# A change to a kernel

A Trainium2 kernel in raw Bass. Each change is traced through the code before it is run; then its result is given, and at the end why.

## The kernel

This version passes the check below. Parts that the changes do not touch are left out, as marked.

~~~python
from contextlib import ExitStack
import concourse.bass as bass
from concourse import mybir
F32 = mybir.dt.float32
BF16 = mybir.dt.bfloat16
I32 = mybir.dt.int32
U8 = mybir.dt.uint8
ALU = mybir.AluOpType
ACT = mybir.ActivationFunctionType
AX = mybir.AxisListType.X
P = 128
KT = 128
BLK = 2 * KT
HW = 8
PARTS = 3
Q_TERM = (0, 1, 2, 0, 1, 0)
K_TERM = (0, 0, 0, 1, 1, 2)
MASK_ROW = len(Q_TERM) * HW
MAX_ROW = MASK_ROW + 1
ROWS = MAX_ROW + PARTS
HALF = 64
BIG = float(2.0 ** 100)
FLOOR = -1.0e9
def padded_keys(T):
    return -(-T // BLK) * BLK
def xattn_moe(nc, x, ctxT, mask, wqT, bq, wkT, bk, wvT, bv, woT, bo, gu, dn, wrT, rb, out, T):
    S, D = x.shape
    QT = S // P
    QC = S // 512
    TP = ctxT.shape[1]
    NB = TP // BLK
    NT = TP // KT
    H = D // HW
    NP = H // 2
    STAGES = NP + 2
    E, _, I2 = gu.shape
    I = I2 // 2
    ER = E - 1
    ICH = [(o, min(P, I - o)) for o in range(0, I, P)]
    NI = len(ICH)
    assert D == P and QC == 2 and QT == 8 and H == 16 and NI == 3 and E % 2 == 0
    k_scr = nc.dram_tensor("k_scr", (H, MAX_ROW, TP), BF16, kind="Internal").ap()
    v_scr = nc.dram_tensor("v_scr", (NT, KT, H * (HW + 1)), F32, kind="Internal").ap()
    q_scr = nc.dram_tensor("q_scr", (PARTS, D, S), BF16, kind="Internal").ap()
    m_scr = nc.dram_tensor("m_scr", (NP, PARTS, 2 * QT, P), BF16, kind="Internal").ap()
    with ExitStack() as ctx:
        def sb(name, shape, dt=F32):
            return ctx.enter_context(nc.sbuf_tensor(name, shape, dt))
        def sem(name):
            return ctx.enter_context(nc.semaphore(name))
        PS = ctx.enter_context(nc.psum_tensor("PS", [P, 8, 512], F32))
        SM = 4
        OB = 6
        x_sb = sb("x_sb", [P, QT, D])
        mask_sb = sb("mask_sb", [P, QT, TP], U8)
        mask_and = sb("mask_and", [P, TP // 4], I32)
        mask_or = sb("mask_or", [P, TP // 4], I32)
        flags_bf = sb("flags_bf", [P, 2, TP], BF16)
        o_sb = flags_bf[:, :, :].rearrange("p a k -> p (a k)")[:, 0:NP * 1024].bitcast(F32) \
            .rearrange("p (s q) -> p s q", s=NP)
        q_parts = flags_bf[:, 0, 0:PARTS * S].rearrange("p (j q) -> p j q", j=PARTS)
        m_ring = mask_and[:, 0:QT * KT].bitcast(BF16).rearrange("p (b t k) -> p b t k", b=2, t=QT)
        acc = mask_or[:, 0:S].bitcast(F32).rearrange("p (t d) -> p t d", t=QT)
        ctx_all = sb("ctx_all", [P, TP])
        prob = ctx_all[:, 0:4096].rearrange("p (b h q) -> p b h q", b=2, h=2)
        k_parts = sb("k_parts", [P, PARTS, TP], BF16)
        late = k_parts[:, :, :].rearrange("p j k -> p (j k)").bitcast(F32)
        sizes = (2 * NI * 512, 2 * 512, 2 * I2, 2 * NI * D)
# ... lines 69 to 73 left out
        q_st = sb("q_st", [P, NP, S], BF16)
        wq_sb = sb("wq_sb", [P, D])
        wk_sb = sb("wk_sb", [P, D])
# ... lines 77 to 79 left out
        bq_sb = sb("bq_sb", [P, 1])
        bk_sb = sb("bk_sb", [P, 1])
# ... lines 82 to 85 left out
        neg_ident = sb("neg_ident", [P, P], BF16)
        ones_f = sb("ones_f", [P, 1])
        ones_b = sb("ones_b", [P, 1], BF16)
# ... lines 89 to 106 left out
        csum = sb("csum", [P, 1])
        csum_b = sb("csum_b", [P, P])
        k_ring = sb("k_ring", [P, 2, 2, KT], BF16)
        v_ring = sb("v_ring", [P, 2, 2 * (HW + 1)])
        tile_max = sb("tile_max", [P, 2, 2 * QT])
# ... lines 112 to 119 left out
        w_all = sb("w_all", [P, E, QT])
        w_cur = sb("w_cur", [P, 2, QT])
        x_in = sem("x_in")
        mask_in = [sem(f"mask_in{t}") for t in range(QT)]
        ctx_in = sem("ctx_in")
        small_in = sem("small_in")
        consts = sem("consts")
        dve_step = sem("dve_step")
        act_step = sem("act_step")
        pe_step = sem("pe_step")
        csum_done = sem("csum_done")
        q_stored = sem("q_stored")
# ... lines 132 to 135 left out
        ctx_copied = sem("ctx_copied")
        k_mm = sem("k_mm")
        v_mm = sem("v_mm")
        k_split = sem("k_split")
# ... lines 140 to 145 left out
        sc_ready = sem("sc_ready")
        exp_done = sem("exp_done")
        sm_ready = sem("sm_ready")
        max_done = sem("max_done")
# ... lines 150 to 161 left out
        y_used = sem("y_used")
        out_done = sem("out_done")
        N_CONST = 13
        N_SMALL = 10
        def pair_slice(L):
            if L < 2:
                return slice(L, L + 3, 2), None, 0
            if L < NP:
                return slice(L - 2, L + 1, 2), 0, 1
            return slice(L - 4, L - 1, 2), 1, None
        V_XN1 = 8
        V_QPARTS = 13
        V_AND = 26
        V_OR = 28
        V_FLAG = 31
        V_MROW = 32
        V_CSUM = 42
        V_NORM = 49
        V_ATT = 56
        V_ATT_T = 57
        V_XN2 = 66
        V_XN2_T = 67
        V_GAP = 80
        def block_of(it, first):
            return nc.s_assert_within(it + first, 0, NB - 1, skip_runtime_bounds_check_because="it < NB - first")
        block = ctx.enter_context(nc.Block())
        @block.sync
        def _(sp):
            sp.sem_inc(v_stored, 16)
            sp.dma_start(x_sb[:, :, :], x.rearrange("(t p) d -> p t d", p=P)).then_inc(x_in, 16)
            for t in range(QT):
                sp.dma_start(mask_sb[:, t, :], mask[t * P:(t + 1) * P, :]).then_inc(mask_in[t], 16)
                if t == QT // 2 - 1:
                    sp.dma_start(ctx_all[:, :], ctxT).then_inc(ctx_in, 16)
            sp.wait_ge(dve_step, V_QPARTS)
            sp.dma_start(q_scr.rearrange("j r q -> r j q"), q_parts[:, :, :]).then_inc(q_stored, 16)
            sp.wait_ge(q_stored, 16)
# ... lines 199 to 206 left out
            sp.wait_ge(ctl_ready, 1)
            first = sp.value_load(ctl[0:1, 0:1], min_val=0, max_val=NB - 1)
            nblk = sp.value_load(ctl[0:1, 2:3], min_val=1, max_val=NB)
            with sp.Fori(0, nblk) as it:
                blk = block_of(it, first)
                sp.wait_ge(v_evac, it + 2)
                sp.dma_start(v_scr[bass.ds(blk * 2, 2), :, :].rearrange("t k n -> k t n"),
# ... lines 214 to 255 left out
        def _(pool):
            made = 0
            def const(ins):
                nonlocal made
                made += 1
                ins.then_inc(consts, 1)
# ... lines 262 to 281 left out
                r0 = h * HALF + MASK_ROW
                pool.dma_start(q_st[r0:r0 + 1 + PARTS, :, :],
                               q_rows[:, :].unsqueeze(1).to_broadcast([1 + PARTS, NP, S])).then_inc(q_rows_in, 16)
            pool.wait_ge(csum_done, 1)
            pool.wait_ge(ctl_ready, 1)
            first = pool.value_load(ctl[0:1, 0:1], min_val=0, max_val=NB - 1)
            mixed = pool.value_load(ctl[0:1, 1:2], min_val=0, max_val=1)
            nblk = pool.value_load(ctl[0:1, 2:3], min_val=1, max_val=NB)
            with pool.Fori(0, nblk) as it:
                blk = block_of(it, first)
                pool.wait_ge(v_mm, it + 1)
                nc.gpsimd.tensor_copy(ctx_blk[:, :], ctx_all[:, bass.ds(blk * BLK, BLK)]).then_inc(ctx_copied, 1)
            pool.wait_ge(k_stored, nblk * (16 * len(K_TERM)))
            pool.wait_ge(v_stored, nblk * 16 + 16)
# ... lines 296 to 317 left out
                            .then_inc(max_in, 16)
        @block.scalar
        def _(act):
            for dst, src in ((wq_sb[:, :], wqT), (bq_sb[:, :], bq), (wk_sb[:, :], wkT), (bk_sb[:, :], bk),
                             (wv_sb[:, :], wvT), (wo_sb[:, :], woT), (wr_sb[:, :], wrT),
                             (bv_sb[:, :], bv.to_broadcast([P, D])), (bo_sb[:, :], bo.to_broadcast([P, D])),
                             (rb_sb[:, :], rb.to_broadcast([P, ER]))):
# ... lines 325 to 328 left out
            def step(ins):
                nonlocal done
                done += 1
                ins.then_inc(act_step, 1)
            def std_dev(v_at):
                act.wait_ge(dve_step, v_at)
                step(nc.scalar.activation(st8[:, 3, :], st8[:, 2, :], ACT.Sqrt))
            std_dev(V_XN1 - 2)
            for c in range(QC):
                act.wait_ge(pe_step, c + 1)
                step(nc.scalar.activation(xnT[:, c * 512:(c + 1) * 512], PS[:, c, :], ACT.Copy))
            act.wait_ge(ctx_in, 16)
            nc.scalar.activation(ctx_all[:, :], ctx_all[:, :], ACT.Copy, accum_out=csum[:, :]).then_inc(csum_done, 1)
            act.wait_ge(dve_step, V_AND)
            act.wait_ge(q_stored, 16)
            step(nc.scalar.activation(flags_bf[:, 0, :], mask_and[:, :].bitcast(U8), ACT.Copy))
            act.wait_ge(ctl_ready, 1)
            nblk = act.value_load(ctl[0:1, 2:3], min_val=1, max_val=NB)
            act.wait_ge(consts, N_CONST)
# ... lines 348 to 350 left out
                nc.scalar.activation(v_blk[:, :, :, 0:HW],
                                     PS[:, 1, 0:2 * D].rearrange("p (t h w) -> p t h w", t=2, w=HW),
                                     ACT.Copy).then_inc(v_evac, 1)
            for L in range(2, STAGES):
                s = L - 2
                with act.Fori(0, nblk) as it:
                    g = act.snap(it + nblk * L)
                    e4 = act.snap((it + nblk * s) * 4)
                    for b in range(2):
                        act.wait_ge(tile_done, g * 2 + (b + 1))
                        for h in range(2):
                            act.wait_ge(sc_ready, e4 + (2 * b + h + 1))
                            nc.scalar.activation(prob[:, b, h, :],
                                                 PS[:, 2 * h:2 * h + 2, :].rearrange("p c q -> p (c q)"),
                                                 ACT.Exp).then_inc(exp_done, 1)
                act.wait_ge(tile_done, nblk * (2 * (L + 1)) + 2)
                nc.scalar.activation(o_sb[:, s, :], PS[:, OB + s % 2, :], ACT.Copy).then_inc(o_evac, 1)
# ... lines 368 to 371 left out
            step(nc.scalar.activation(xnT[:, 0:512], PS[:, 0, :], ACT.Copy))
            act.wait_ge(dve_step, V_GAP)
            step(nc.scalar.activation(rs[:, 3, :], rs[:, 2, :], ACT.Exp))
            assert done == 8, done
            with act.Fori(0, E // 2) as i:
                for b in range(2):
                    for c in range(QC):
# ... lines 379 to 384 left out
        def _(pe):
            done = 0
            def step(ins):
                nonlocal done
                done += 1
                ins.then_inc(pe_step, 1)
            def transpose_tiles(src, c, bank):
                for j in range(4):
                    last = nc.tensor.transpose(PS[:, bank, j * P:(j + 1) * P], src[:, 4 * c + j, :], ident[:, :])
                step(last)
# ... lines 395 to 397 left out
            pe.wait_ge(dve_step, V_XN1)
            for c in range(QC):
                transpose_tiles(tmp_b, c, c)
            pe.wait_ge(small_in, 16 * N_SMALL)
            for c in range(QC):
                pe.wait_ge(act_step, 2 + c)
                step(nc.tensor.matmul(PS[:, 2 + c, :], wq_sb[:, :], xnT[:, c * 512:(c + 1) * 512],
                                      start=True, stop=True))
            pe.wait_ge(act_step, 4)
            pe.wait_ge(dve_step, V_OR)
            with pe.Fori(0, NT) as t:
                for a in range(2):
                    nc.tensor.matmul(PS[:, 4, bass.ds(t + a * NT, 1)], flags_bf[:, a, bass.ds(t * KT, KT)],
                                     ones_b[:, :], start=True, stop=True)
            pe.drain().then_inc(pe_step, 1)
            done += 1
            pe.wait_ge(dve_step, V_FLAG)
            step(nc.tensor.transpose(PS[0:NT, 6, 0:P], flag[:, 0, :], ident[:, :]))
            step(nc.tensor.matmul(PS[0:1, 5, 0:2 * NT], ones_f[:, :], flag[:, 1:3, :].rearrange("p a t -> p (a t)"),
                                  start=True, stop=True))
            pe.wait_ge(ctl_ready, 1)
            mixed = pe.value_load(ctl[0:1, 1:2], min_val=0, max_val=1)
            nblk = pe.value_load(ctl[0:1, 2:3], min_val=1, max_val=NB)
            with pe.Fori(0, nblk) as it:
                pe.wait_ge(ctx_copied, it + 1)
                pe.wait_ge(k_split, it * 5 + 5)
                nc.tensor.matmul(PS[:, 0, 0:BLK], wk_sb[:, :], ctx_blk[:, :], start=True, stop=True) \
                    .then_inc(k_mm, 1)
                pe.wait_ge(v_evac, it + 1)
# ... lines 427 to 434 left out
            def attention_blocks(L, masked):
                _, exp_at, max_at = pair_slice(L)
                s = L - 2
                def head_scores(e4, b):
                    for h in range(2):
                        pe.wait_ge(exp_done, e4 + (2 * b + h + 1))
                        r = slice(h * HALF, h * HALF + ROWS)
                        for c in range(QC):
                            last = nc.tensor.matmul(PS[:, 2 * h + c, :], k_ring[r, b, exp_at, :],
                                                    q_st[r, s, c * 512:(c + 1) * 512],
                                                    start=True, stop=not masked)
                            if masked:
                                for j in range(4):
                                    last = nc.tensor.matmul(PS[:, 2 * h + c, j * P:(j + 1) * P],
                                                            m_ring[:, b, 4 * c + j, :], neg_ident[:, :],
                                                            start=False, stop=j == 3)
                        last.then_inc(sc_ready, 1)
                def max_units(u8, b, ends_tile):
                    for u in range(4):
                        g, h = divmod(u, 2)
                        pe.wait_ge(max_done, u8 + (4 * b + u + 1))
                        r = slice(h * HALF, h * HALF + ROWS)
                        for j in range(4):
                            t = 4 * g + j
                            last = nc.tensor.matmul(PS[:, SM + u % 2, j * KT:(j + 1) * KT],
                                                    q_st[r, L, t * P:(t + 1) * P], k_ring[r, b, max_at, :],
                                                    start=True, stop=not masked)
                            if masked:
                                last = nc.tensor.matmul(PS[:, SM + u % 2, j * KT:(j + 1) * KT],
                                                        neg_ident[:, :], m_ring[:, b, t, :],
                                                        start=False, stop=True)
                        last.then_inc(sm_ready, 1)
                    if ends_tile:
                        pe.wait_ge(sm_ready, u8 + (4 * b + 4))
                        pe.sem_inc(tile_done, 1)
                def weighted_values(e4, b):
                    pe.wait_ge(exp_done, e4 + (2 * b + 2 + 2))
                    for g in range(4):
                        h, c = divmod(g, 2)
                        last = nc.tensor.matmul(PS[32 * g:32 * g + HW + 1, OB + s % 2, :],
                                                v_ring[:, b, h * (HW + 1):(h + 1) * (HW + 1)],
                                                prob[:, b, h, c * 512:(c + 1) * 512],
                                                start=False, stop=True, skip_group_check=True)
                    last.then_inc(tile_done, 1)
                with pe.Fori(0, nblk) as it:
                    g = pe.snap(it + nblk * L)
                    u8 = pe.snap(g * 8)
                    if exp_at is not None:
                        e4 = pe.snap((it + nblk * s) * 4)
                    for b in range(2):
                        pe.wait_ge(ring_in[b], g * 48 + 48)
                        if masked:
                            pe.wait_ge(mask_tile, g * 2 + (b + 1))
                        if exp_at is not None:
                            head_scores(e4, b)
                            if b == 1:
                                weighted_values(e4, 0)
                        if max_at is not None:
                            max_units(u8, b, exp_at is None)
                    if exp_at is not None:
                        weighted_values(e4, 1)
            for L in range(STAGES):
                if L >= 2:
                    s = L - 2
# ... lines 499 to 512 left out
            pe.wait_ge(dve_step, V_ATT)
            for c in range(QC):
                transpose_tiles(tmp_a, c, c)
            pe.wait_ge(act_step, 5)
            pe.wait_ge(dve_step, V_ATT_T)
            for t in range(QT):
                last = nc.tensor.matmul(PS[:, 2 + t // 4, (t % 4) * P:(t % 4 + 1) * P], xnT[:, t * P:(t + 1) * P],
                                        wo_sb[:, :], start=True, stop=True)
            step(last)
            pe.wait_ge(dve_step, V_XN2)
            for c in range(QC):
                transpose_tiles(tmp_b, c, c)
            pe.wait_ge(act_step, 7)
            pe.wait_ge(dve_step, V_XN2_T)
            for t in range(QT):
                last = nc.tensor.matmul(PS[:, 6, t * ER:(t + 1) * ER], xnT[:, t * P:(t + 1) * P], wr_sb[:, :],
# ... lines 529 to 561 left out
        def _(dve):
            done = 0
            def step(ins, wait=True):
                nonlocal done
                done += 1
                ins.then_inc(dve_step, 1)
                if wait:
                    dve.wait_ge(dve_step, done)
            def per_tile(v):
                return v.unsqueeze(2).to_broadcast([P, QT, D])
            def mark(value):
                assert done == value, (done, value)
            def layernorm(src, root):
                step(nc.vector.tensor_reduce(st8[:, 0, :], src[:, :, :], AX, ALU.add))
                step(nc.vector.tensor_scalar(st8[:, 1, :], st8[:, 0, :], -1.0 / D, None, ALU.mult))
                step(nc.vector.tensor_tensor(tmp_b[:, :, :], src[:, :, :], per_tile(st8[:, 1, :]), ALU.add))
                step(nc.vector.tensor_tensor(tmp_a[:, :, :], tmp_b[:, :, :], tmp_b[:, :, :], ALU.mult))
                step(nc.vector.tensor_reduce(st8[:, 0, :], tmp_a[:, :, :], AX, ALU.add))
                step(nc.vector.tensor_scalar(st8[:, 2, :], st8[:, 0, :], 1.0 / D, 1e-5, ALU.mult, ALU.add))
                dve.wait_ge(act_step, root)
                step(nc.vector.reciprocal(st8[:, 4, :], st8[:, 3, :]))
                step(nc.vector.tensor_tensor(tmp_b[:, :, :], tmp_b[:, :, :], per_tile(st8[:, 4, :]), ALU.mult))
            dve.sem_inc(k_split, 5)
            dve.wait_ge(x_in, 16)
            layernorm(x_sb, 1)
            mark(V_XN1)
            dve.wait_ge(small_in, 16 * N_SMALL)
            dve.wait_ge(pe_step, 4)
            q32 = tmp_b[:, :, :].rearrange("p t d -> p (t d)")
            rest = tmp_a[:, :, :].rearrange("p t d -> p (t d)")
# ... lines 592 to 594 left out
            step(nc.vector.tensor_copy(q_parts[:, 1, :], rest))
            step(nc.vector.tensor_tensor(q_parts[:, 2, :], rest, q_parts[:, 1, :], ALU.subtract))
            mark(V_QPARTS)
            words = [mask_sb[:, t, :].bitcast(I32) for t in range(QT)]
            dve.wait_ge(mask_in[0], 16)
            for t in range(1, QT):
                dve.wait_ge(mask_in[t], 16)
                step(nc.vector.tensor_tensor(mask_and[:, :], words[0] if t == 1 else mask_and[:, :], words[t],
                                             ALU.bitwise_and))
                if t == QT - 1:
                    mark(V_AND)
                step(nc.vector.tensor_tensor(mask_or[:, :], words[0] if t == 1 else mask_or[:, :], words[t],
                                             ALU.bitwise_or))
            step(nc.vector.tensor_copy(flags_bf[:, 1, :], mask_or[:, :].bitcast(U8)))
            mark(V_OR)
            dve.wait_ge(pe_step, 5)
            step(nc.vector.tensor_scalar(flag[:, 0, :], PS[:, 4, 0:NT], P - 0.5, None, ALU.is_ge))
            step(nc.vector.tensor_scalar(flag[:, 1, :], flag[:, 0, :], -1.0, 1.0, ALU.mult, ALU.add))
# ... lines 613 to 626 left out
            step(nc.vector.tensor_reduce(row[:, 3, 0:1], row[:, 0, NB:2 * NB], AX, ALU.max))
            step(nc.vector.tensor_scalar(ctl[:, 2:3], row[:, 2, 0:1], -1.0, 1.0, ALU.mult, ALU.add))
            nc.vector.tensor_scalar(ctl[:, 1:2], row[:, 3, 0:1], 0.5, None, ALU.is_ge).then_inc(ctl_ready, 1)
            step(nc.vector.tensor_tensor(acc[:, :, :], x_sb[:, :, :],
                                         bo_sb[:, :].unsqueeze(1).to_broadcast([P, QT, D]), ALU.add))
            step(nc.vector.tensor_copy(e_rank_f[:, :], e_rank[:, :]))
            dve.wait_ge(csum_done, 1)
            step(nc.vector.tensor_copy(csum_b[:, :], csum[:, :].to_broadcast([P, P])))
            mark(V_CSUM)
            dve.wait_ge(ctl_ready, 1)
            first = dve.value_load(ctl[0:1, 0:1], min_val=0, max_val=NB - 1)
            nblk = dve.value_load(ctl[0:1, 2:3], min_val=1, max_val=NB)
# ... lines 639 to 657 left out
            for L in range(NP):
                if L:
                    nc.vector.memset(run_max[:, 0:2 * QT], FLOOR).then_inc(max_init, 1)
                dve.wait_ge(max_init, 2 + L)
                with dve.Fori(0, nblk) as it:
                    g = dve.snap(it + nblk * L)
                    u8 = dve.snap(g * 8)
                    dve.wait_ge(max_fold, g * 2 + 2)
                    for b in range(2):
                        for u in range(4):
                            qg, h = divmod(u, 2)
                            dve.wait_ge(sm_ready, u8 + (4 * b + u + 1))
                            n0 = h * QT + 4 * qg
                            nc.vector.tensor_reduce(tile_max[:, b, n0:n0 + 4],
                                                    PS[:, SM + u % 2, :].rearrange("p (t k) -> p t k", k=KT),
                                                    AX, ALU.max).then_inc(max_done, 1)
                    dve.wait_ge(max_done, u8 + 8 + 2)
                    nc.vector.tensor_tensor(tile_max[:, 0, :], tile_max[:, 0, :], tile_max[:, 1, :], ALU.max) \
                        .then_inc(max_fold, 1)
                    dve.wait_ge(max_fold, g * 2 + (1 + 2))
# ... lines 678 to 689 left out
                dve.wait_ge(max_split, 5 * L + 4)
                nc.vector.tensor_tensor(max_p[:, 2, :], max_r[:, :], max_p[:, 1, :], ALU.subtract) \
                    .then_inc(max_split, 1)
            dve.wait_ge(pe_step, 15)
            o_t = PS[:, :, :].rearrange("p s (n r) -> p (s n) r", r=32)
            step(nc.vector.tensor_scalar(none_l[:, :], o_t[:, :, HW], 0.0, None, ALU.is_equal))
            step(nc.vector.tensor_tensor(den[:, :], o_t[:, :, HW], none_l[:, :], ALU.add))
            step(nc.vector.reciprocal(den[:, :], den[:, :]))
            def heads_of(v, h, c):
                return v[:, 4 * c:4 * c + 4, :].rearrange("p j (s h w) -> p s j h w", h=2, w=HW)[:, :, :, h, :]
            def of_group(v, h, c):
                return v[:, :].rearrange("p (s j g) -> p s j g", s=NP, g=4)[:, :, :, 2 * h + c] \
                    .unsqueeze(3).to_broadcast([P, NP, 4, HW])
# ... lines 703 to 725 left out
            flat = acc[:, :, :].rearrange("p t d -> p (t d)")
            step(nc.vector.scalar_tensor_tensor(flat, PS[:, 2:4, :].rearrange("p c q -> p (c q)"),
                                                float(HW) ** -0.5, flat, ALU.mult, ALU.add))
            layernorm(acc, 6)
            mark(V_XN2)
            dve.wait_ge(pe_step, 21)
            step(nc.vector.tensor_copy(xnT[:, 512:1024], PS[:, 1, :]))
            mark(V_XN2_T)
            def per_expert(v):
                return v.unsqueeze(2).to_broadcast([P, QT, ER])
            rank = e_rank_f[:, :].unsqueeze(1).to_broadcast([P, QT, ER])
            def pick(logits, top, hot, tmp):
                step(nc.vector.tensor_reduce(top, logits, AX, ALU.max))
                step(nc.vector.tensor_tensor(hot, logits, per_expert(top), ALU.is_equal))
                step(nc.vector.tensor_tensor(tmp, hot, rank, ALU.mult))
                step(nc.vector.tensor_reduce(rs[:, 1, :], tmp, AX, ALU.max))
                step(nc.vector.tensor_tensor(hot, tmp, per_expert(rs[:, 1, :]), ALU.is_equal))
# ... lines 743 to 748 left out
            pick(rt[:, 2, :, :], rs[:, 4, :], rt[:, 3, :, :], rt[:, 4, :, :])
            step(nc.vector.tensor_tensor(rs[:, 2, :], rs[:, 4, :], rs[:, 0, :], ALU.subtract))
            mark(V_GAP)
            dve.wait_ge(act_step, 8)
            step(nc.vector.tensor_scalar(rs[:, 1, :], rs[:, 3, :], 1.0, None, ALU.add))
            step(nc.vector.reciprocal(rs[:, 1, :], rs[:, 1, :]))
            step(nc.vector.tensor_tensor(rs[:, 5, :], rs[:, 3, :], rs[:, 1, :], ALU.mult))
# ... lines 756 to 765 left out
                def hidden(b, c):
                    dve.wait_ge(y_ready, i * 4 + (2 * b + c + 1))
                    for ic, (_, n) in enumerate(ICH):
                        k = 6 * b + 3 * c + ic
                        dve.wait_ge(silu_done, i * 12 + (k + 1))
                        nc.vector.tensor_tensor(hid[0:n, c, ic, :], sg[0:n, k % 2, :], PS[0:n, 2 + k % 2, :],
                                                ALU.mult).then_inc(hid_done, 1)
# ... lines 773 to 790 left out
def kernel(**inputs):
# ... lines 792 to 797 left out
    S, D = x.shape
    T = a["ctx_1024"].shape[1]
    front = padded_keys(T) - T
    I = a[ff + "sg"].shape[0]
# ... lines 802 to 817 left out
    args = {n: nc.dram_tensor(f"in_{n}", v.shape, mybir.dt.from_np(v.dtype), kind="ExternalInput").ap()
            for n, v in arrays.items()}
    out = nc.dram_tensor("out", (1, S, D), F32, kind="ExternalOutput").ap()
# ... lines 821 to 824 left out
~~~

## The check

Each version is built for the chip and then run in the instruction-level simulator with its race detector on. The run must end, and the outputs must be finite and agree with the reference within bounds. A version can fail by a data race, a semaphore race, a deadlock, NaN or inf, wrong values, a read of memory that it has not written, or a refusal by the build. The simulator fills memory that was never written with NaN and refuses most reads of bytes that still belong to an earlier tile. The race detector takes semaphore waits and drains, with what follows from them, as order. Queue order serves between TensorE's matmuls and transposes, except in the row-tile case below; on another engine it does not order a compute instruction's write after an earlier compute instruction's read, whatever the distance. It also counts as data races, when nothing orders them, two engines on one PSUM bank and 32-partition quadrant, reads included; two matmuls from different row tiles of one tiling mode into one bank and quadrant; and two Pool instructions in which different Q7 cores both read or both write the same 16 partitions, the cores being counted from each operand's start partition. A wait on an engine's compute instruction covers its earlier compute instructions. Most reads of SBUF or PSUM bytes last written under another tensor's name are refused, padding included.

## Change 1, to the kernel above

~~~diff
--- before.py
+++ after.py
@@ -38,6 +38,8 @@
     ER = E - 1
     ICH = [(o, min(P, I - o)) for o in range(0, I, P)]
     NI = len(ICH)
+    PIECES = [(t, min(8, NT - t)) for t in range(0, NT, 8)]
+    MW = 8 * KT // 4
     assert D == P and QC == 2 and QT == 8 and H == 16 and NI == 3 and E % 2 == 0
     k_scr = nc.dram_tensor("k_scr", (H, MAX_ROW, TP), BF16, kind="Internal").ap()
     v_scr = nc.dram_tensor("v_scr", (NT, KT, H * (HW + 1)), F32, kind="Internal").ap()
@@ -49,7 +51,7 @@
         def sem(name):
             return ctx.enter_context(nc.semaphore(name))
         PS = ctx.enter_context(nc.psum_tensor("PS", [P, 8, 512], F32))
-        SM = 4
+        SM = 2
         OB = 6
         x_sb = sb("x_sb", [P, QT, D])
         mask_sb = sb("mask_sb", [P, QT, TP], U8)
@@ -58,11 +60,13 @@
         flags_bf = sb("flags_bf", [P, 2, TP], BF16)
         o_sb = flags_bf[:, :, :].rearrange("p a k -> p (a k)")[:, 0:NP * 1024].bitcast(F32) \
             .rearrange("p (s q) -> p s q", s=NP)
-        q_parts = flags_bf[:, 0, 0:PARTS * S].rearrange("p (j q) -> p j q", j=PARTS)
         m_ring = mask_and[:, 0:QT * KT].bitcast(BF16).rearrange("p (b t k) -> p b t k", b=2, t=QT)
         acc = mask_or[:, 0:S].bitcast(F32).rearrange("p (t d) -> p t d", t=QT)
         ctx_all = sb("ctx_all", [P, TP])
-        prob = ctx_all[:, 0:4096].rearrange("p (b h q) -> p b h q", b=2, h=2)
+        tree = [[ctx_all[:, o + n:o + n + w].bitcast(I32) for n, w in ((0, 4 * MW), (4 * MW, 2 * MW))]
+                for o in (0, 6 * MW)]
+        q_parts = ctx_all[:, 4096:4096 + PARTS * S // 2].bitcast(BF16).rearrange("p (j q) -> p j q", j=PARTS)
+        prob = ctx_all[:, 0:4096].rearrange("p (b v q) -> p b v q", b=2, v=2 * QC)
         k_parts = sb("k_parts", [P, PARTS, TP], BF16)
         late = k_parts[:, :, :].rearrange("p j k -> p (j k)").bitcast(F32)
         sizes = (2 * NI * 512, 2 * 512, 2 * I2, 2 * NI * D)
@@ -120,8 +124,12 @@
         w_all = sb("w_all", [P, E, QT])
         w_cur = sb("w_cur", [P, 2, QT])
         x_in = sem("x_in")
-        mask_in = [sem(f"mask_in{t}") for t in range(QT)]
+        mask_in = [sem(f"mask_in{n}") for n in range(len(PIECES))]
+        mask_tree = sem("mask_tree")
+        mask_cast = sem("mask_cast")
         ctx_in = sem("ctx_in")
+        ctx_full = sem("ctx_full")
+        q_weights = sem("q_weights")
         small_in = sem("small_in")
         consts = sem("consts")
         dve_step = sem("dve_step")
@@ -162,7 +170,7 @@
         y_used = sem("y_used")
         out_done = sem("out_done")
         N_CONST = 13
-        N_SMALL = 10
+        N_SMALL = 8
         def pair_slice(L):
             if L < 2:
                 return slice(L, L + 3, 2), None, 0
@@ -171,17 +179,14 @@
             return slice(L - 4, L - 1, 2), 1, None
         V_XN1 = 8
         V_QPARTS = 13
-        V_AND = 26
-        V_OR = 28
-        V_FLAG = 31
-        V_MROW = 32
-        V_CSUM = 42
-        V_NORM = 49
-        V_ATT = 56
-        V_ATT_T = 57
-        V_XN2 = 66
-        V_XN2_T = 67
-        V_GAP = 80
+        V_FLAG = 16
+        V_MROW = 17
+        V_NORM = 34
+        V_ATT = 41
+        V_ATT_T = 42
+        V_XN2 = 51
+        V_XN2_T = 52
+        V_GAP = 65
         def block_of(it, first):
             return nc.s_assert_within(it + first, 0, NB - 1, skip_runtime_bounds_check_because="it < NB - first")
         block = ctx.enter_context(nc.Block())
@@ -189,10 +194,12 @@
         def _(sp):
             sp.sem_inc(v_stored, 16)
             sp.dma_start(x_sb[:, :, :], x.rearrange("(t p) d -> p t d", p=P)).then_inc(x_in, 16)
-            for t in range(QT):
-                sp.dma_start(mask_sb[:, t, :], mask[t * P:(t + 1) * P, :]).then_inc(mask_in[t], 16)
-                if t == QT // 2 - 1:
-                    sp.dma_start(ctx_all[:, :], ctxT).then_inc(ctx_in, 16)
+            sp.dma_start(wq_sb[:, :], wqT).then_inc(q_weights, 16)
+            sp.dma_start(bq_sb[:, :], bq).then_inc(q_weights, 16)
+            for n, (t0, nt) in enumerate(PIECES):
+                cols = slice(t0 * KT, (t0 + nt) * KT)
+                sp.dma_start(mask_sb[:, :, cols], mask.rearrange("(t p) k -> p t k", p=P)[:, :, cols]) \
+                    .then_inc(mask_in[n], 16)
             sp.wait_ge(dve_step, V_QPARTS)
             sp.dma_start(q_scr.rearrange("j r q -> r j q"), q_parts[:, :, :]).then_inc(q_stored, 16)
             sp.wait_ge(q_stored, 16)
@@ -207,6 +214,9 @@
             sp.wait_ge(ctl_ready, 1)
             first = sp.value_load(ctl[0:1, 0:1], min_val=0, max_val=NB - 1)
             nblk = sp.value_load(ctl[0:1, 2:3], min_val=1, max_val=NB)
+            with sp.Fori(0, nblk) as it:
+                cols = bass.ds(block_of(it, first) * BLK, BLK)
+                sp.dma_start(ctx_all[:, cols], ctxT[:, cols]).then_inc(ctx_in, 16)
             with sp.Fori(0, nblk) as it:
                 blk = block_of(it, first)
                 sp.wait_ge(v_evac, it + 2)
@@ -282,13 +292,14 @@
                 r0 = h * HALF + MASK_ROW
                 pool.dma_start(q_st[r0:r0 + 1 + PARTS, :, :],
                                q_rows[:, :].unsqueeze(1).to_broadcast([1 + PARTS, NP, S])).then_inc(q_rows_in, 16)
-            pool.wait_ge(csum_done, 1)
             pool.wait_ge(ctl_ready, 1)
             first = pool.value_load(ctl[0:1, 0:1], min_val=0, max_val=NB - 1)
             mixed = pool.value_load(ctl[0:1, 1:2], min_val=0, max_val=1)
             nblk = pool.value_load(ctl[0:1, 2:3], min_val=1, max_val=NB)
+            all_in = pool.snap(nblk * 16)
             with pool.Fori(0, nblk) as it:
                 blk = block_of(it, first)
+                pool.wait_ge(ctx_in, all_in)
                 pool.wait_ge(v_mm, it + 1)
                 nc.gpsimd.tensor_copy(ctx_blk[:, :], ctx_all[:, bass.ds(blk * BLK, BLK)]).then_inc(ctx_copied, 1)
             pool.wait_ge(k_stored, nblk * (16 * len(K_TERM)))
@@ -318,7 +329,7 @@
                             .then_inc(max_in, 16)
         @block.scalar
         def _(act):
-            for dst, src in ((wq_sb[:, :], wqT), (bq_sb[:, :], bq), (wk_sb[:, :], wkT), (bk_sb[:, :], bk),
+            for dst, src in ((wk_sb[:, :], wkT), (bk_sb[:, :], bk),
                              (wv_sb[:, :], wvT), (wo_sb[:, :], woT), (wr_sb[:, :], wrT),
                              (bv_sb[:, :], bv.to_broadcast([P, D])), (bo_sb[:, :], bo.to_broadcast([P, D])),
                              (rb_sb[:, :], rb.to_broadcast([P, ER]))):
@@ -337,11 +348,12 @@
             for c in range(QC):
                 act.wait_ge(pe_step, c + 1)
                 step(nc.scalar.activation(xnT[:, c * 512:(c + 1) * 512], PS[:, c, :], ACT.Copy))
-            act.wait_ge(ctx_in, 16)
-            nc.scalar.activation(ctx_all[:, :], ctx_all[:, :], ACT.Copy, accum_out=csum[:, :]).then_inc(csum_done, 1)
-            act.wait_ge(dve_step, V_AND)
-            act.wait_ge(q_stored, 16)
-            step(nc.scalar.activation(flags_bf[:, 0, :], mask_and[:, :].bitcast(U8), ACT.Copy))
+            for n, (t0, nt) in enumerate(PIECES):
+                act.wait_ge(mask_tree, 6 * (n + 1))
+                for a, m in enumerate((mask_and, mask_or)):
+                    nc.scalar.activation(flags_bf[:, a, t0 * KT:(t0 + nt) * KT],
+                                         m[:, t0 * KT // 4:(t0 + nt) * KT // 4].bitcast(U8),
+                                         ACT.Copy).then_inc(mask_cast, 1)
             act.wait_ge(ctl_ready, 1)
             nblk = act.value_load(ctl[0:1, 2:3], min_val=1, max_val=NB)
             act.wait_ge(consts, N_CONST)
@@ -351,17 +363,21 @@
                 nc.scalar.activation(v_blk[:, :, :, 0:HW],
                                      PS[:, 1, 0:2 * D].rearrange("p (t h w) -> p t h w", t=2, w=HW),
                                      ACT.Copy).then_inc(v_evac, 1)
+            act.wait_ge(ctx_copied, nblk)
+            act.dma_start(ctx_all[:, :], ctxT).then_inc(ctx_full, 16)
+            act.wait_ge(ctx_full, 16)
+            nc.scalar.activation(ctx_all[:, :], ctx_all[:, :], ACT.Copy, accum_out=csum[:, :]).then_inc(csum_done, 1)
+            act.wait_ge(csum_done, 1)
             for L in range(2, STAGES):
                 s = L - 2
                 with act.Fori(0, nblk) as it:
                     g = act.snap(it + nblk * L)
-                    e4 = act.snap((it + nblk * s) * 4)
+                    e8 = act.snap((it + nblk * s) * 8)
                     for b in range(2):
                         act.wait_ge(tile_done, g * 2 + (b + 1))
-                        for h in range(2):
-                            act.wait_ge(sc_ready, e4 + (2 * b + h + 1))
-                            nc.scalar.activation(prob[:, b, h, :],
-                                                 PS[:, 2 * h:2 * h + 2, :].rearrange("p c q -> p (c q)"),
+                        for v in range(2 * QC):
+                            act.wait_ge(sc_ready, e8 + (4 * b + v + 1))
+                            nc.scalar.activation(prob[:, b, v, :], PS[:, v % 2, :],
                                                  ACT.Exp).then_inc(exp_done, 1)
                 act.wait_ge(tile_done, nblk * (2 * (L + 1)) + 2)
                 nc.scalar.activation(o_sb[:, s, :], PS[:, OB + s % 2, :], ACT.Copy).then_inc(o_evac, 1)
@@ -372,7 +388,7 @@
             step(nc.scalar.activation(xnT[:, 0:512], PS[:, 0, :], ACT.Copy))
             act.wait_ge(dve_step, V_GAP)
             step(nc.scalar.activation(rs[:, 3, :], rs[:, 2, :], ACT.Exp))
-            assert done == 8, done
+            assert done == 7, done
             with act.Fori(0, E // 2) as i:
                 for b in range(2):
                     for c in range(QC):
@@ -398,29 +414,30 @@
             pe.wait_ge(dve_step, V_XN1)
             for c in range(QC):
                 transpose_tiles(tmp_b, c, c)
-            pe.wait_ge(small_in, 16 * N_SMALL)
+            pe.wait_ge(q_weights, 32)
             for c in range(QC):
                 pe.wait_ge(act_step, 2 + c)
                 step(nc.tensor.matmul(PS[:, 2 + c, :], wq_sb[:, :], xnT[:, c * 512:(c + 1) * 512],
                                       start=True, stop=True))
-            pe.wait_ge(act_step, 4)
-            pe.wait_ge(dve_step, V_OR)
-            with pe.Fori(0, NT) as t:
+            for n, (t0, nt) in enumerate(PIECES):
+                pe.wait_ge(mask_cast, 2 * (n + 1))
                 for a in range(2):
-                    nc.tensor.matmul(PS[:, 4, bass.ds(t + a * NT, 1)], flags_bf[:, a, bass.ds(t * KT, KT)],
-                                     ones_b[:, :], start=True, stop=True)
-            pe.drain().then_inc(pe_step, 1)
-            done += 1
+                    for t in range(t0, t0 + nt):
+                        last = nc.tensor.matmul(PS[:, 4, t + a * NT:t + a * NT + 1],
+                                                flags_bf[:, a, t * KT:(t + 1) * KT], ones_b[:, :],
+                                                start=True, stop=True)
+            step(last)
             pe.wait_ge(dve_step, V_FLAG)
             step(nc.tensor.transpose(PS[0:NT, 6, 0:P], flag[:, 0, :], ident[:, :]))
             step(nc.tensor.matmul(PS[0:1, 5, 0:2 * NT], ones_f[:, :], flag[:, 1:3, :].rearrange("p a t -> p (a t)"),
                                   start=True, stop=True))
+            pe.wait_ge(small_in, 16 * N_SMALL)
             pe.wait_ge(ctl_ready, 1)
             mixed = pe.value_load(ctl[0:1, 1:2], min_val=0, max_val=1)
             nblk = pe.value_load(ctl[0:1, 2:3], min_val=1, max_val=NB)
             with pe.Fori(0, nblk) as it:
                 pe.wait_ge(ctx_copied, it + 1)
-                pe.wait_ge(k_split, it * 5 + 5)
+                pe.wait_ge(k_split, it * 5 + 1)
                 nc.tensor.matmul(PS[:, 0, 0:BLK], wk_sb[:, :], ctx_blk[:, :], start=True, stop=True) \
                     .then_inc(k_mm, 1)
                 pe.wait_ge(v_evac, it + 1)
@@ -435,64 +452,65 @@
             def attention_blocks(L, masked):
                 _, exp_at, max_at = pair_slice(L)
                 s = L - 2
-                def head_scores(e4, b):
-                    for h in range(2):
-                        pe.wait_ge(exp_done, e4 + (2 * b + h + 1))
+                def head_scores(e8, b):
+                    for v in range(2 * QC):
+                        c, h = divmod(v, 2)
+                        pe.wait_ge(exp_done, e8 + (4 * b + v + 1))
                         r = slice(h * HALF, h * HALF + ROWS)
-                        for c in range(QC):
-                            last = nc.tensor.matmul(PS[:, 2 * h + c, :], k_ring[r, b, exp_at, :],
-                                                    q_st[r, s, c * 512:(c + 1) * 512],
-                                                    start=True, stop=not masked)
+                        last = nc.tensor.matmul(PS[:, h, :], k_ring[r, b, exp_at, :],
+                                                q_st[r, s, c * 512:(c + 1) * 512],
+                                                start=True, stop=not masked)
+                        if masked:
+                            for j in range(4):
+                                last = nc.tensor.matmul(PS[:, h, j * P:(j + 1) * P],
+                                                        m_ring[:, b, 4 * c + j, :], neg_ident[:, :],
+                                                        start=False, stop=j == 3)
+                        last.then_inc(sc_ready, 1)
+                def max_units(u4, b, ends_tile):
+                    for u in range(2):
+                        pe.wait_ge(max_done, u4 + (2 * b + u + 1))
+                        for j in range(4):
+                            t = 4 * u + j
+                            for h in range(2):
+                                r = slice(h * HALF, h * HALF + ROWS)
+                                last = nc.tensor.matmul(PS[:, SM + 2 * u + h, j * KT:(j + 1) * KT],
+                                                        q_st[r, L, t * P:(t + 1) * P], k_ring[r, b, max_at, :],
+                                                        start=True, stop=not masked)
                             if masked:
-                                for j in range(4):
-                                    last = nc.tensor.matmul(PS[:, 2 * h + c, j * P:(j + 1) * P],
-                                                            m_ring[:, b, 4 * c + j, :], neg_ident[:, :],
-                                                            start=False, stop=j == 3)
-                        last.then_inc(sc_ready, 1)
-                def max_units(u8, b, ends_tile):
-                    for u in range(4):
-                        g, h = divmod(u, 2)
-                        pe.wait_ge(max_done, u8 + (4 * b + u + 1))
-                        r = slice(h * HALF, h * HALF + ROWS)
-                        for j in range(4):
-                            t = 4 * g + j
-                            last = nc.tensor.matmul(PS[:, SM + u % 2, j * KT:(j + 1) * KT],
-                                                    q_st[r, L, t * P:(t + 1) * P], k_ring[r, b, max_at, :],
-                                                    start=True, stop=not masked)
-                            if masked:
-                                last = nc.tensor.matmul(PS[:, SM + u % 2, j * KT:(j + 1) * KT],
-                                                        neg_ident[:, :], m_ring[:, b, t, :],
-                                                        start=False, stop=True)
+                                for h in range(2):
+                                    last = nc.tensor.matmul(PS[:, SM + 2 * u + h, j * KT:(j + 1) * KT],
+                                                            neg_ident[:, :], m_ring[:, b, t, :],
+                                                            start=False, stop=True)
                         last.then_inc(sm_ready, 1)
                     if ends_tile:
-                        pe.wait_ge(sm_ready, u8 + (4 * b + 4))
+                        pe.wait_ge(sm_ready, u4 + (2 * b + 2))
                         pe.sem_inc(tile_done, 1)
-                def weighted_values(e4, b):
-                    pe.wait_ge(exp_done, e4 + (2 * b + 2 + 2))
+                def weighted_values(e8, b):
+                    pe.wait_ge(exp_done, e8 + (4 * b + 4 + 2))
                     for g in range(4):
                         h, c = divmod(g, 2)
                         last = nc.tensor.matmul(PS[32 * g:32 * g + HW + 1, OB + s % 2, :],
                                                 v_ring[:, b, h * (HW + 1):(h + 1) * (HW + 1)],
-                                                prob[:, b, h, c * 512:(c + 1) * 512],
+                                                prob[:, b, 2 * c + h, :],
                                                 start=False, stop=True, skip_group_check=True)
                     last.then_inc(tile_done, 1)
                 with pe.Fori(0, nblk) as it:
                     g = pe.snap(it + nblk * L)
-                    u8 = pe.snap(g * 8)
+                    u4 = pe.snap(g * 4)
                     if exp_at is not None:
-                        e4 = pe.snap((it + nblk * s) * 4)
+                        e8 = pe.snap((it + nblk * s) * 8)
                     for b in range(2):
                         pe.wait_ge(ring_in[b], g * 48 + 48)
                         if masked:
                             pe.wait_ge(mask_tile, g * 2 + (b + 1))
                         if exp_at is not None:
-                            head_scores(e4, b)
+                            head_scores(e8, b)
                             if b == 1:
-                                weighted_values(e4, 0)
+                                weighted_values(e8, 0)
                         if max_at is not None:
-                            max_units(u8, b, exp_at is None)
+                            max_units(u4, b, exp_at is None)
                     if exp_at is not None:
-                        weighted_values(e4, 1)
+                        weighted_values(e8, 1)
             for L in range(STAGES):
                 if L >= 2:
                     s = L - 2
@@ -513,7 +531,7 @@
             pe.wait_ge(dve_step, V_ATT)
             for c in range(QC):
                 transpose_tiles(tmp_a, c, c)
-            pe.wait_ge(act_step, 5)
+            pe.wait_ge(act_step, 4)
             pe.wait_ge(dve_step, V_ATT_T)
             for t in range(QT):
                 last = nc.tensor.matmul(PS[:, 2 + t // 4, (t % 4) * P:(t % 4 + 1) * P], xnT[:, t * P:(t + 1) * P],
@@ -522,7 +540,7 @@
             pe.wait_ge(dve_step, V_XN2)
             for c in range(QC):
                 transpose_tiles(tmp_b, c, c)
-            pe.wait_ge(act_step, 7)
+            pe.wait_ge(act_step, 6)
             pe.wait_ge(dve_step, V_XN2_T)
             for t in range(QT):
                 last = nc.tensor.matmul(PS[:, 6, t * ER:(t + 1) * ER], xnT[:, t * P:(t + 1) * P], wr_sb[:, :],
@@ -585,7 +603,27 @@
             dve.wait_ge(x_in, 16)
             layernorm(x_sb, 1)
             mark(V_XN1)
-            dve.wait_ge(small_in, 16 * N_SMALL)
+            def mask_piece(n):
+                t0, nt = PIECES[n]
+                w0, w = t0 * KT // 4, nt * KT // 4
+                pairs = ((mask_and, tree[0], ALU.bitwise_and), (mask_or, tree[1], ALU.bitwise_or))
+                dve.wait_ge(mask_in[n], 16)
+                words = mask_sb[:, :, t0 * KT:(t0 + nt) * KT].bitcast(I32)
+                for m, (four, _), op in pairs:
+                    four = four.rearrange("p (t w) -> p t w", t=4)[:, :, 0:w]
+                    nc.vector.tensor_tensor(four, words[:, 0:4, :], words[:, 4:8, :], op).then_inc(mask_tree, 1)
+                for a, (m, (four, two), op) in enumerate(pairs):
+                    dve.wait_ge(mask_tree, 6 * n + 1 + a)
+                    four = four.rearrange("p (t w) -> p t w", t=4)[:, :, 0:w]
+                    two = two.rearrange("p (t w) -> p t w", t=2)[:, :, 0:w]
+                    nc.vector.tensor_tensor(two, four[:, 0:2, :], four[:, 2:4, :], op).then_inc(mask_tree, 1)
+                for a, (m, (_, two), op) in enumerate(pairs):
+                    dve.wait_ge(mask_tree, 6 * n + 3 + a)
+                    two = two.rearrange("p (t w) -> p t w", t=2)[:, :, 0:w]
+                    nc.vector.tensor_tensor(m[:, w0:w0 + w], two[:, 0, :], two[:, 1, :], op).then_inc(mask_tree, 1)
+            mask_piece(0)
+            mask_piece(1)
+            dve.wait_ge(q_weights, 32)
             dve.wait_ge(pe_step, 4)
             q32 = tmp_b[:, :, :].rearrange("p t d -> p (t d)")
             rest = tmp_a[:, :, :].rearrange("p t d -> p (t d)")
@@ -595,18 +633,8 @@
             step(nc.vector.tensor_copy(q_parts[:, 1, :], rest))
             step(nc.vector.tensor_tensor(q_parts[:, 2, :], rest, q_parts[:, 1, :], ALU.subtract))
             mark(V_QPARTS)
-            words = [mask_sb[:, t, :].bitcast(I32) for t in range(QT)]
-            dve.wait_ge(mask_in[0], 16)
-            for t in range(1, QT):
-                dve.wait_ge(mask_in[t], 16)
-                step(nc.vector.tensor_tensor(mask_and[:, :], words[0] if t == 1 else mask_and[:, :], words[t],
-                                             ALU.bitwise_and))
-                if t == QT - 1:
-                    mark(V_AND)
-                step(nc.vector.tensor_tensor(mask_or[:, :], words[0] if t == 1 else mask_or[:, :], words[t],
-                                             ALU.bitwise_or))
-            step(nc.vector.tensor_copy(flags_bf[:, 1, :], mask_or[:, :].bitcast(U8)))
-            mark(V_OR)
+            for n in range(2, len(PIECES)):
+                mask_piece(n)
             dve.wait_ge(pe_step, 5)
             step(nc.vector.tensor_scalar(flag[:, 0, :], PS[:, 4, 0:NT], P - 0.5, None, ALU.is_ge))
             step(nc.vector.tensor_scalar(flag[:, 1, :], flag[:, 0, :], -1.0, 1.0, ALU.mult, ALU.add))
@@ -627,12 +655,12 @@
             step(nc.vector.tensor_reduce(row[:, 3, 0:1], row[:, 0, NB:2 * NB], AX, ALU.max))
             step(nc.vector.tensor_scalar(ctl[:, 2:3], row[:, 2, 0:1], -1.0, 1.0, ALU.mult, ALU.add))
             nc.vector.tensor_scalar(ctl[:, 1:2], row[:, 3, 0:1], 0.5, None, ALU.is_ge).then_inc(ctl_ready, 1)
+            dve.wait_ge(mask_cast, 2 * len(PIECES))
+            dve.wait_ge(small_in, 16 * N_SMALL)
             step(nc.vector.tensor_tensor(acc[:, :, :], x_sb[:, :, :],
                                          bo_sb[:, :].unsqueeze(1).to_broadcast([P, QT, D]), ALU.add))
             step(nc.vector.tensor_copy(e_rank_f[:, :], e_rank[:, :]))
-            dve.wait_ge(csum_done, 1)
-            step(nc.vector.tensor_copy(csum_b[:, :], csum[:, :].to_broadcast([P, P])))
-            mark(V_CSUM)
+            dve.wait_ge(small_in, 16 * N_SMALL)
             dve.wait_ge(ctl_ready, 1)
             first = dve.value_load(ctl[0:1, 0:1], min_val=0, max_val=NB - 1)
             nblk = dve.value_load(ctl[0:1, 2:3], min_val=1, max_val=NB)
@@ -661,17 +689,17 @@
                 dve.wait_ge(max_init, 2 + L)
                 with dve.Fori(0, nblk) as it:
                     g = dve.snap(it + nblk * L)
-                    u8 = dve.snap(g * 8)
+                    u4 = dve.snap(g * 4)
                     dve.wait_ge(max_fold, g * 2 + 2)
                     for b in range(2):
-                        for u in range(4):
-                            qg, h = divmod(u, 2)
-                            dve.wait_ge(sm_ready, u8 + (4 * b + u + 1))
-                            n0 = h * QT + 4 * qg
-                            nc.vector.tensor_reduce(tile_max[:, b, n0:n0 + 4],
-                                                    PS[:, SM + u % 2, :].rearrange("p (t k) -> p t k", k=KT),
+                        for u in range(2):
+                            dve.wait_ge(sm_ready, u4 + (2 * b + u + 1))
+                            nc.vector.tensor_reduce(tile_max[:, b, :].rearrange("p (h t) -> p h t", h=2)
+                                                    [:, :, 4 * u:4 * u + 4],
+                                                    PS[:, SM + 2 * u:SM + 2 * u + 2, :]
+                                                    .rearrange("p h (t k) -> p h t k", k=KT),
                                                     AX, ALU.max).then_inc(max_done, 1)
-                    dve.wait_ge(max_done, u8 + 8 + 2)
+                    dve.wait_ge(max_done, u4 + 4 + 2)
                     nc.vector.tensor_tensor(tile_max[:, 0, :], tile_max[:, 0, :], tile_max[:, 1, :], ALU.max) \
                         .then_inc(max_fold, 1)
                     dve.wait_ge(max_fold, g * 2 + (1 + 2))
@@ -690,6 +718,8 @@
                 dve.wait_ge(max_split, 5 * L + 4)
                 nc.vector.tensor_tensor(max_p[:, 2, :], max_r[:, :], max_p[:, 1, :], ALU.subtract) \
                     .then_inc(max_split, 1)
+            dve.wait_ge(csum_done, 1)
+            step(nc.vector.tensor_copy(csum_b[:, :], csum[:, :].to_broadcast([P, P])))
             dve.wait_ge(pe_step, 15)
             o_t = PS[:, :, :].rearrange("p s (n r) -> p (s n) r", r=32)
             step(nc.vector.tensor_scalar(none_l[:, :], o_t[:, :, HW], 0.0, None, ALU.is_equal))
@@ -726,7 +756,7 @@
             flat = acc[:, :, :].rearrange("p t d -> p (t d)")
             step(nc.vector.scalar_tensor_tensor(flat, PS[:, 2:4, :].rearrange("p c q -> p (c q)"),
                                                 float(HW) ** -0.5, flat, ALU.mult, ALU.add))
-            layernorm(acc, 6)
+            layernorm(acc, 5)
             mark(V_XN2)
             dve.wait_ge(pe_step, 21)
             step(nc.vector.tensor_copy(xnT[:, 512:1024], PS[:, 1, :]))
@@ -749,7 +779,7 @@
             pick(rt[:, 2, :, :], rs[:, 4, :], rt[:, 3, :, :], rt[:, 4, :, :])
             step(nc.vector.tensor_tensor(rs[:, 2, :], rs[:, 4, :], rs[:, 0, :], ALU.subtract))
             mark(V_GAP)
-            dve.wait_ge(act_step, 8)
+            dve.wait_ge(act_step, 7)
             step(nc.vector.tensor_scalar(rs[:, 1, :], rs[:, 3, :], 1.0, None, ALU.add))
             step(nc.vector.reciprocal(rs[:, 1, :], rs[:, 1, :]))
             step(nc.vector.tensor_tensor(rs[:, 5, :], rs[:, 3, :], rs[:, 1, :], ALU.mult))
~~~

### Trace

1. The diff, hunk by hunk.
 - Constants: `PIECES`, `MW = 256`; `SM` 4→2; `tree`, `q_parts`, `prob` views over `ctx_all`.
 - Semaphores: `mask_in` per piece; new `mask_tree`, `mask_cast`, `ctx_full`, `q_weights`; `N_SMALL` 10→8; the `V_*` marks renumbered, with V_AND, V_OR, V_CSUM removed.
 - SP: wq/bq loads, mask loads by column piece, `ctx_all` loaded per block after `ctl_ready`.
 - Pool: waits `ctx_in` for `all_in`; no longer waits csum.
 - ACT: eight small loads; casts per piece; full `ctx_all` reload and csum after the K/V loop; exp per 512-column unit; step total 8→7.
 - PE: `q_weights` wait, unrolled mask matmuls, `k_split` wait +5→+1, scores in banks 0-1, maxima in banks 2-5, `act_step` renumbered.
 - DVE: `mask_piece`, new waits, two-bank reduces, csum copy moved, `act_step` renumbered.

2. Views. Each tree takes 6·256 = 1536 words, two take 0..3071. `q_parts` takes 4096..5631 (1536 fp32 = 3072 bf16 = 3·1024). They are disjoint. Is `ctx_all` wide enough? This needs TP ≥ 5632. T is set in `kernel`, partly left out, so the printed lines do not settle it. All views belong to the one tensor `ctx_all`, so no other tensor's name is read.

3. Does the mask tree order its reuse on DVE? Piece n makes six increments: four-and 6n+1, four-or 6n+2, two-and 6n+3, two-or 6n+4, final-and 6n+5, final-or 6n+6.
 - Inside a piece, the second level waits 6n+1 and 6n+2 and the third waits 6n+3 and 6n+4. Each read follows its producer.
 - Piece 1 writes `four` of tree 0 with no wait on `mask_tree` of its own. The reader, two-and of piece 0 (count 3), was waited by `dve.wait_ge(mask_tree, 6 * n + 3 + a)`; two-or (4) likewise with a=1.
 - Piece 1 writes `two` after waiting 7, which covers all six of piece 0. The last piece repeats this, with smaller w inside the same 256-word strides.
 - Operands: `words[:, 0:4, :]` is [P,4,w], `four` is [P,4,w], `two` [P,2,w]; all int32 in SBUF at the same start partition. Column offsets are multiples of 1024 bytes, so they are aligned.

4. Mask flags. ACT waits `6 * (n + 1)` and makes two casts per piece; PE waits `2 * (n + 1)`, which is exact. The unrolled matmuls write distinct columns of bank 4 and accumulate nothing; the Trainium skill's PSUM page says `first_mm` clears bits and not data, so finished columns survive. `step(last)` makes pe_step 5, as DVE awaits. `mask_or` is reused as `acc` behind `dve.wait_ge(mask_cast, 2 * len(PIECES))`; `mask_and` is reused only past `ctl_ready`, which follows pe_step 5 and therefore every cast.

5. Could the start-up deadlock? DVE runs `mask_piece(0)` and `(1)` before waiting pe_step 4. PE reaches 4 from `q_weights` 32 and act_step 3. ACT makes steps 2 and 3 before its mask waits. Pieces 2 onward follow V_QPARTS and need only DMA. No cycle exists.

6. Marks. V_QPARTS 13, three flag steps 16, row 17. The old distance from V_MROW to V_CSUM was 10, csum included; now 9 steps give 26, csum later gives 27, and seven more give V_NORM 34. The rest: 41, 42, 51, 52, 65, with the old distances 7, 1, 9, 1, 13. ACT loses one step: 5→4, 6→5, 7→6, 8→7 all match. Small loads now count 8: wk, bk, wv, wo, wr, bv, bo, rb. An unseen use of `V_CSUM` cannot be tested; no printed line uses it outside the removed mark.

7. `ctx_all` lifetime. SP waits `q_stored` 16 and `ctl_ready` before its block loads, so the q DMA's read and every tree access are past. Pool waits nblk·16, the full total, so no partial DMA count is relied on. Its copies read only loaded columns. ACT waits `ctx_copied` ≥ nblk, which places Pool's reads and the SP writes before the full reload. Then `ctx_full` 16, the in-place sum, and `act.wait_ge(csum_done, 1)` before `prob` overwrites columns 0..4095. Padding columns are loaded too, as before.

8. csum consumer. DVE copies csum before waiting pe_step 15. Seven PE steps are printed before attention, and pe_step 21 at the second XN2 transpose leaves 16 for one step between 15 and the `tmp_a` transposes. That step lies in left-out lines; a V_NORM wait of 34 would cover csum at 27. ACT does not wait on DVE's csum copy before it makes `csum_done`, so no cycle forms there.

9. `k_split` +1. DVE seeds 5. For it=0 the wait is 1; for it=1 it is 6, the first split of block 0; for it=nblk−1 the first of block nblk−2. Does the overwrite of bank 0 race with DVE? Only if a later split still reads PSUM. The split loop is in left-out lines 639 to 657. Does removing the wait for all five also remove order that DVE took through `k_mm`? A chain shaped like the q split (sum, copy, subtract, copy, subtract) has its fifth step behind a wait on the fourth, which covers the readers of the fp32 sum. An in-place remainder would differ, and the printed lines do not show one. No fault is established, though this remains an exposure.

10. Scores. `exp_done` is seeded so that two units are free: the old wait 2b+h+1 and the old end +2 show it. New unit n = 4b+v waits e8+n+1: n=0 waits 1, n=2 waits 3 (unit 0 evacuated from bank 0), n=7 waits 8 (unit 5 out of bank 1). `weighted_values(b=0)` waits e8+6, four exps plus the seed; b=1 waits e8+10. ACT's `PS[:, v % 2, :]` is bank h, and `prob[:, b, 2 * c + h, :]` matches v = 2c+h. The `tile_done` wait on ACT still holds back the rewrite of `prob[:, b]`.

11. Maxima. Unit u takes banks 2+2u+h: u=0 banks 2,3; u=1 banks 4,5. Seed 2; the wait u4+2b+u+1 for b=1,u=0 is 3, so b=0's unit 0 has been reduced. DVE ends on u4+6; `sm_ready` ends at u4+2b+2.
 Do two row tiles meet in one bank? h=0 rows 0..51 always land in even banks, h=1 rows 64..115 in odd ones, in scores as well. The mask matmul has 128 rows, another tiling mode, and follows in queue order.
 Is h=0 covered by an increment on h=1's matmul? The Trainium skill's TensorE page states that matmuls start and end in program order, so it is.
 With a mask, each column j is completed by its start=False matmul before the next start clears that bank's bits.

12. Reduce operands. Input [P,2,4,128], output `tile_max` columns h·8+4u..+3 as [P,2,4]: the same layout as the old n0. ACT holds banks 0-1, DVE 2-5, values 6-7, so no two engines share a bank here. The later transposes reuse banks 2-5 after the last exp stage, which needs max rows derived from the last reduces.

13. Weighing. The printed waits and counts agree everywhere. The riskiest new access is the rewrite of `ctx_all` by the tree, q parts, block loads, full load and prob; `act.wait_ge(ctx_copied, nblk)` with `act.wait_ge(csum_done, 1)` closes it. Remaining doubt sits in the unseen split loop (a race, if anything) and in TP. The forecast is a pass.

Verdict before the run: it passes the check (chance of passing: 75 in 100).

### Result

The version passed the check.

## Why change 1 passed

A near version failed with a data race:

~~~text
PsumBankConflict: PSUM bank conflict (core 0): DVE READ(PS) and the earlier PE WRITE(PS) both use PSUM bank 4, partitions 0-31, and nothing orders them: the earlier instruction is PE instruction #138 and engine DVE is only synchronized with PE instructions through #135.
Prior Instruction I-2128 :  PE Matmult out=[dt.float32@PS_set+2432:[[4096, 128], [1, 128]]] in=[dt.bfloat16@k_ring_set:[[512, 52], [1, 128]], dt.bfloat16@q_st_set+384:[[8192, 52], [1, 128]]] start_tensor_calc=True stop_tensor_calc=True tile_size=(64, 128) tile_position=(0, 0) 
[cut]
~~~

From that version to this one (the hunks that bear on the fault; 3 others are left out):

~~~diff
--- before.py
+++ after.py
@@ -52,5 +52,5 @@
             return ctx.enter_context(nc.semaphore(name))
         PS = ctx.enter_context(nc.psum_tensor("PS", [P, 8, 512], F32))
-        SM = 4
+        SM = 2
         OB = 6
         x_sb = sb("x_sb", [P, QT, D])
@@ -454,52 +453,51 @@
                 _, exp_at, max_at = pair_slice(L)
                 s = L - 2
-                def head_scores(e4, b):
-                    for c in range(QC):
-                        pe.wait_ge(exp_done, e4 + (2 * b + c + 1))
-                        for h in range(2):
-                            r = slice(h * HALF, h * HALF + ROWS)
-                            last = nc.tensor.matmul(PS[:, 2 * c + h, :], k_ring[r, b, exp_at, :],
-                                                    q_st[r, s, c * 512:(c + 1) * 512],
-                                                    start=True, stop=not masked)
+                def head_scores(e8, b):
+                    for v in range(2 * QC):
+                        c, h = divmod(v, 2)
+                        pe.wait_ge(exp_done, e8 + (4 * b + v + 1))
+                        r = slice(h * HALF, h * HALF + ROWS)
+                        last = nc.tensor.matmul(PS[:, h, :], k_ring[r, b, exp_at, :],
+                                                q_st[r, s, c * 512:(c + 1) * 512],
+                                                start=True, stop=not masked)
                         if masked:
-                            for h in range(2):
-                                for j in range(4):
-                                    last = nc.tensor.matmul(PS[:, 2 * c + h, j * P:(j + 1) * P],
-                                                            m_ring[:, b, 4 * c + j, :], neg_ident[:, :],
-                                                            start=False, stop=j == 3)
+                            for j in range(4):
+                                last = nc.tensor.matmul(PS[:, h, j * P:(j + 1) * P],
+                                                        m_ring[:, b, 4 * c + j, :], neg_ident[:, :],
+                                                        start=False, stop=j == 3)
                         last.then_inc(sc_ready, 1)
-                def max_units(u8, b, ends_tile):
-                    for u in range(4):
-                        pe.wait_ge(max_done, u8 + (4 * b + u + 1))
-                        for t in (2 * u, 2 * u + 1):
-                            n0 = (t % 4) * KT
+                def max_units(u4, b, ends_tile):
+                    for u in range(2):
+                        pe.wait_ge(max_done, u4 + (2 * b + u + 1))
+                        for j in range(4):
+                            t = 4 * u + j
                             for h in range(2):
                                 r = slice(h * HALF, h * HALF + ROWS)
-                                last = nc.tensor.matmul(PS[:, SM + h, n0:n0 + KT],
+                                last = nc.tensor.matmul(PS[:, SM + 2 * u + h, j * KT:(j + 1) * KT],
                                                         q_st[r, L, t * P:(t + 1) * P], k_ring[r, b, max_at, :],
                                                         start=True, stop=not masked)
                             if masked:
                                 for h in range(2):
-                                    last = nc.tensor.matmul(PS[:, SM + h, n0:n0 + KT],
+                                    last = nc.tensor.matmul(PS[:, SM + 2 * u + h, j * KT:(j + 1) * KT],
                                                             neg_ident[:, :], m_ring[:, b, t, :],
                                                             start=False, stop=True)
                         last.then_inc(sm_ready, 1)
                     if ends_tile:
-                        pe.wait_ge(sm_ready, u8 + (4 * b + 4))
+                        pe.wait_ge(sm_ready, u4 + (2 * b + 2))
                         pe.sem_inc(tile_done, 1)
-                def weighted_values(e4, b):
-                    pe.wait_ge(exp_done, e4 + (2 * b + 2 + 2))
+                def weighted_values(e8, b):
+                    pe.wait_ge(exp_done, e8 + (4 * b + 4 + 2))
                     for g in range(4):
                         h, c = divmod(g, 2)
                         last = nc.tensor.matmul(PS[32 * g:32 * g + HW + 1, OB + s % 2, :],
                                                 v_ring[:, b, h * (HW + 1):(h + 1) * (HW + 1)],
-                                                prob[:, b, c, h * 512:(h + 1) * 512],
+                                                prob[:, b, 2 * c + h, :],
                                                 start=False, stop=True, skip_group_check=True)
                     last.then_inc(tile_done, 1)
                 with pe.Fori(0, nblk) as it:
                     g = pe.snap(it + nblk * L)
-                    u8 = pe.snap(g * 8)
+                    u4 = pe.snap(g * 4)
                     if exp_at is not None:
-                        e4 = pe.snap((it + nblk * s) * 4)
+                        e8 = pe.snap((it + nblk * s) * 8)
                     for b in range(2):
                         pe.wait_ge(ring_in[b], g * 48 + 48)
@@ -692,15 +690,15 @@
                 with dve.Fori(0, nblk) as it:
                     g = dve.snap(it + nblk * L)
-                    u8 = dve.snap(g * 8)
+                    u4 = dve.snap(g * 4)
                     dve.wait_ge(max_fold, g * 2 + 2)
                     for b in range(2):
-                        for u in range(4):
-                            dve.wait_ge(sm_ready, u8 + (4 * b + u + 1))
+                        for u in range(2):
+                            dve.wait_ge(sm_ready, u4 + (2 * b + u + 1))
                             nc.vector.tensor_reduce(tile_max[:, b, :].rearrange("p (h t) -> p h t", h=2)
-                                                    [:, :, 2 * u:2 * u + 2],
-                                                    PS[:, SM:SM + 2, (u % 2) * 256:(u % 2) * 256 + 256]
+                                                    [:, :, 4 * u:4 * u + 4],
+                                                    PS[:, SM + 2 * u:SM + 2 * u + 2, :]
                                                     .rearrange("p h (t k) -> p h t k", k=KT),
                                                     AX, ALU.max).then_inc(max_done, 1)
-                    dve.wait_ge(max_done, u8 + 8 + 2)
+                    dve.wait_ge(max_done, u4 + 4 + 2)
                     nc.vector.tensor_tensor(tile_max[:, 0, :], tile_max[:, 0, :], tile_max[:, 1, :], ALU.max) \
                         .then_inc(max_fold, 1)
~~~

The easiest place to break is the maxima. `pe.wait_ge(max_done, u4 + (2 * b + u + 1))` lets two units run ahead, because `max_done` is seeded with two. PE therefore writes unit 1 while DVE reduces unit 0. `PS[:, SM + 2 * u + h, j * KT:(j + 1) * KT]` gives unit 0 banks 2 and 3 and unit 1 banks 4 and 5. Unit 0 of b=1 waits for count 3, so unit 0 of b=0 has already been reduced.

The near version kept the two-unit lead but used `PS[:, SM + h, n0:n0 + KT]` with SM = 4: different columns of the same banks 4 and 5.

Its message fits. Offset 2432 is 4·512 + 384, and `q_st_set+384` is t=3, L=0, so the write belongs to unit 1, h=0. Unmasked, each unit has four matmuls. If #135 ended unit 0, #138 is the third of unit 1, which matches. The DVE read is likely unit 0's reduce.

The rule, in the check and in the Trainium skill's PSUM page, goes by bank and quadrant, not by address. Room for four maxima banks came from confining scores to banks 0 and 1 (`PS[:, h, :]`).

On a chip. No chip run of this version is shown, and a pass in the simulator leaves that open.

The trace in hindsight. The forecast was right. Step 11 decided it: "u=0 banks 2,3; u=1 banks 4,5", with seed 2 and wait 3 for b=1,u=0. Those numbers recount correctly, and step 12's separation of the score, maxima and value banks agrees with the code. Its words "no two engines share a bank here" are too wide: PE writes every one of these banks, and ACT also reads banks 6 and 7 (`PS[:, OB + s % 2, :]`), so semaphore waits, not the bank split, order those pairs. 

Step 12's "later transposes reuse banks 2-5" rests on left-out lines; the printed `tmp_a` and `tmp_b` transposes use banks 0 and 1, and `o_t` reads all eight banks. Step 8 inferred an unseen PE step, and step 9 guessed the shape of the split loop.

The pass settles the open doubts for the simulator: the width of `ctx_all`, the `k_split` wait of +1, and any unseen use of `V_CSUM`.

To carry over. When a change regroups PSUM units that a producer may run ahead on, list the whole banks of the unit being written and the unit being read. Accessed by two engines, disjoint columns of one bank and quadrant still conflict unless a wait orders them.
